# A change to a kernel

A Trainium2 kernel in raw Bass. Each change is traced through the code before it is run; then its result is given, and at the end why.

## The inputs

From the reference program:

~~~python
kernel_name = 'mk_decoder_postln_d4_seqx_r8_480f0d'
~~~

The reference program's inputs, by name, type and shape:

~~~text
x: float32 [8, 256, 256]
ctx_2048: float32 [8, 64, 256]
mask_BxS2_bk0: bool [8, 64]
L0_attn_W_qkv: float32 [768, 256]
L0_attn_b_qkv: float32 [768]
L0_attn_W_out: float32 [256, 256]
L0_attn_b_out: float32 [256]
L0_xattn_Wq: float32 [256, 256]
L0_xattn_bq: float32 [256]
L0_xattn_Wkv: float32 [256, 512]
L0_xattn_bkv: float32 [512]
L0_xattn_Wp: float32 [256, 256]
L0_xattn_bp: float32 [256]
L0_ffn_w1: float32 [704, 256]
L0_ffn_w2: float32 [704, 256]
L0_ffn_w3: float32 [256, 704]
L1_attn_w_qkv: float32 [5120, 256]
L1_attn_w_o: float32 [256, 2048]
L1_attn_q_norm_w: float32 [128]
L1_attn_q_norm_b: float32 [128]
L1_attn_k_norm_w: float32 [128]
L1_attn_k_norm_b: float32 [128]
L1_xattn_wq: float32 [256, 256]
L1_xattn_bq: float32 [256]
L1_xattn_wkv: float32 [512, 256]
L1_xattn_bkv: float32 [512]
L1_xattn_wp: float32 [256, 256]
L1_xattn_bp: float32 [256]
L1_ffn_w1: float32 [1024, 256]
L1_ffn_g1: float32 [256]
L1_ffn_w2: float32 [1024, 256]
L1_ffn_g2: float32 [256]
L1_ffn_w3: float32 [256, 1024]
L1_ffn_g3: float32 [1024]
L2_attn_Wq: float32 [256, 256]
L2_attn_Wk: float32 [256, 256]
L2_attn_Wv: float32 [256, 256]
L2_attn_Wo: float32 [256, 256]
L2_attn_rms_w: float32 [256]
L2_xattn_Wq: float32 [256, 256]
L2_xattn_Wg: float32 [256, 256]
L2_xattn_bg: float32 [256]
L2_xattn_Wkv: float32 [512, 256]
L2_xattn_Wo: float32 [256, 256]
L2_ffn_gate_w: float32 [1024, 256]
L2_ffn_gate_b: float32 [1024]
L2_ffn_val_w: float32 [1024, 256]
L2_ffn_val_b: float32 [1024]
L2_ffn_out_w: float32 [256, 1024]
L2_ffn_out_b: float32 [256]
L3_attn_Wq: float32 [256, 4096]
L3_attn_Wk: float32 [256, 512]
L3_attn_Wv: float32 [256, 512]
L3_attn_Wo: float32 [4096, 256]
L3_attn_q_norm_w: float32 [128]
L3_attn_k_norm_w: float32 [128]
L3_ffn_w_gate: float32 [1024, 256]
L3_ffn_w_up: float32 [1024, 256]
L3_ffn_w_down: float32 [256, 1024]
~~~

## The kernel

This version passes the check below. Parts that the changes do not touch are left out, as marked.

~~~python
from contextlib import ExitStack
import numpy as np
import concourse.bass as bass
from concourse import mybir
P = 128
SEQS = 8
TOK = 256
TT = TOK // P
DM = 256
KC = DM // P
CTX = 64
HEADS = 16
# ... lines 13 to 28 left out
ACT = mybir.ActivationFunctionType
AX = mybir.AxisListType
BLOBS = [
    ("L0A", [("w", (KC, 3 * DM)), ("wo", (KC, DM)), ("bqk", (2 * KC,)), ("bv", (DM,)), ("bo", (DM,)), ("par", (2,))]),
    ("L0X", [("wq", (KC, DM)), ("wk", (KC, DM)), ("wv", (KC, DM)), ("wp", (KC, DM)), ("bq", (DM,)), ("bk", (DM,)),
             ("bv", (KC,)), ("bp", (DM,))]),
    ("L0F", [("w1", (KC, F704)), ("w2", (KC, F704)), ("w3", (6, DM))]),
    ("L1A", [("wq", (KC, 2048)), ("wg", (KC, 2048)), ("wk", (KC, 512)), ("wv", (KC, 512)), ("wo", (16, DM)),
             ("gb", (4, WIDE)), ("gbs", (4, WIDE)), ("cs", (TT, 2, WIDE))]),
    ("L1X", [("wq", (KC, DM)), ("wp", (KC, DM)), ("wk", (KC, DM)), ("wv", (KC, DM)),
             ("bq", (KC,)), ("bk", (KC,)), ("bv", (DM,)), ("bp", (DM,)), ("hm", (HEADS // KC,)), ("um", (2,))]),
    ("L1F", [("w1", (KC, F1024)), ("w2", (KC, F1024)), ("w3", (8, DM)), ("g1", (DM,)), ("g2", (DM,)), ("g3", (F1024,))]),
    ("L2A", [("wqk", (KC, 512)), ("wv", (KC, DM)), ("wo", (PCH, DM)), ("rms", (PCH,)), ("cs", (TT, 2, DM)),
             ("qd", (HEADS,)), ("kd", (HEADS,)), ("dm", (HEADS, P)), ("hb", (P,))]),
    ("L2X", [("wq", (KC, DM)), ("wg", (KC, DM)), ("wk", (KC, DM)), ("wv", (KC, DM)), ("wo", (KC, DM)), ("bg", (DM,)),
             ("bd", (136,))]),
    ("L2F", [("w1", (KC, F1024)), ("w2", (KC, F1024)), ("w3", (8, DM)), ("b1", (F1024,)), ("b2", (F1024,)), ("b3", (DM,)),
             ("bm", (4,))]),
    ("L3A", [("wq", (KC, 4096)), ("wk", (KC, 512)), ("wv", (KC, 512)), ("wo", (32, DM)), ("gb", (4, WIDE)),
             ("gbs", (4, WIDE)), ("cs", (TT, 2, WIDE))]),
    ("L3X", [("cr", (SEQS, DM))]),
    ("L3F", [("w1", (KC, F1024)), ("w2", (KC, F1024)), ("w3", (8, DM)), ("h128", (P,))]),
]
CONSTS = [("ident", (P,)), ("causal", (P,)), ("cT", (KC, SEQS, CTX))]
def columns(shape):
    return int(np.prod(shape))
def width(entries):
    return sum(columns(s) for _, s in entries)
class Views(dict):
    def __init__(self, tile, entries):
        at = 0
        for name, shape in entries:
            n = columns(shape)
            ap = tile[:, at:at + n]
            if len(shape) == 2:
                ap = ap.rearrange("p (a b) -> p a b", a=shape[0])
            if len(shape) == 3:
                ap = ap.rearrange("p (a b c) -> p a b c", a=shape[0], b=shape[1])
            self[name] = ap
            at += n
class Counted:
    def __init__(self, eng, own):
        self.eng, self.own, self.count = eng, own, {}
    def __call__(self, ins, sem=None, free=False):
        sem = self.own if sem is None else sem
        ins.then_inc(sem, 1)
        self.count[id(sem)] = self.count.get(id(sem), 0) + 1
        if not free:
            self.eng.wait_ge(sem, self.count[id(sem)])
class Core:
    def __init__(self, nc, ctx):
        self.nc, self.ctx = nc, ctx
        big = max(width(e) for n, (_, e) in enumerate(BLOBS) if n % 2)
        small = max(width(e) for n, (_, e) in enumerate(BLOBS) if n % 2 == 0)
        self.region = [self.sb("weights_a", [P, small]), self.sb("weights_b", [P, big])]
        self.X = self.sb("X", [P, (SEQS + 2) * TT, DM])
        self.const = self.sb("const", [P, width(CONSTS)])
        self.k = Views(self.const, CONSTS)
        self.idb = self.sb("idb", [P, P], BF16)
        self.idh = self.sb("idh", [P, P], F16)
        self.causal = self.sb("causal_bf", [P, P], BF16)
        self.ones = self.sb("ones", [P, P])
        self.mhalf = self.sb("mhalf", [P, 16])
        self.eps = self.sb("eps", [P, 1])
        self.magic = self.sb("magic", [P, 1])
        self.mask = self.sb("mask", [P, SEQS * CTX // 4], U32)
        self.Xc = self.sb("Xc", [P, TT, DM])
        self.XT = self.sb("XT", [P, KC, TOK])
        self.R = self.sb("R", [P, TT, DM])
        self.On = self.sb("On", [P, TT, DM])
        self.oT = self.sb("oT", [P, KC, TOK])
        self.st = self.sb("st", [P, TT, 6])
        self.mv = self.sb("mv", [P, TT, 2])
        self.ve = self.sb("ve", [P, TT])
        self.rs = self.sb("rs", [P, TT])
        self.ps = ctx.enter_context(nc.psum_tensor("ps", [P, 8, 512], F32))
        self.loaded = [ctx.enter_context(nc.semaphore(f"loaded_{name}")) for name, _ in BLOBS]
    def sb(self, name, shape, dt=F32):
        return self.ctx.enter_context(self.nc.sbuf_tensor("s_" + name, shape, dt))
    def bank(self, n, dt=F32):
# ... lines 109 to 114 stand in the diff
        self.sems = []
        self.tag = BLOBS[n][0]
        self.w = Views(core.region[n % 2], BLOBS[n][1])
        self.loaded = core.loaded[n]
        (self.x_copied, self.xT_made, self.xT_ready, self.y_made, self.var_ready, self.rstd_ready,
         self.vec_step, self.on_ready, self.oT_made, self.oT_ready, self.y_read) = self.sem(
            "x_copied", "xT_made", "xT_ready", "y_made", "var_ready", "rstd_ready", "vec_step", "on_ready", "oT_made",
            "oT_ready", "y_read")
    def __enter__(self):
        return self
    def __exit__(self, *a):
        self.ctx.close()
    def sb(self, name, shape, dt=F32):
        return self.ctx.enter_context(self.nc.sbuf_tensor(f"{self.tag}_{name}", shape, dt))
    def sem(self, *names):
        new = [self.ctx.enter_context(self.nc.semaphore(f"{self.tag}_{name}")) for name in names]
        self.sems += new
        return new
    def clear(self):
        with self.nc.Block() as block:
            @block.gpsimd
            def _(pool):
                numbers = sorted(s.num for s in self.sems)
                first = numbers[0]
                for n, after in zip(numbers, numbers[1:] + [None]):
                    if after != n + 1:
                        pool.sem_clear(range(first, n + 1))
                        first = after
    def vec_take_x(self, v, i):
        c = self.core
        v(v.eng.tensor_copy(c.Xc[:], c.X[:, bass.ds((i + 1) * TT, TT), :]), self.x_copied)
    def pe_turn_x(self, pe, bank=0, t=0):
        c = self.core
        pe.wait_ge(self.x_copied, t + 1)
        xt = c.bank(bank).rearrange("p (k t) -> p k t", k=KC)
        for k in range(KC):
            for j in range(TT):
                last = pe.transpose(xt[:, k, j * P:(j + 1) * P], c.Xc[:, j, k * P:(k + 1) * P], c.k["ident"])
        last.then_inc(self.xT_made, 1)
    def pe_turn_rows(self, pe, bank=0, t=0):
        c = self.core
        if t:
            pe.wait_ge(self.xT_ready, t)
        xt = c.bank(bank).rearrange("p (k t) -> p k t", k=KC)
        for k in range(KC):
            for j in range(TT):
                last = pe.transpose(xt[:, k, j * P:(j + 1) * P], c.X[:, (t + 1) * TT + j, k * P:(k + 1) * P], c.k["ident"])
        last.then_inc(self.xT_made, 1)
    def act_xT(self, a, bank=0, t=0):
        c = self.core
        a.wait_ge(self.xT_made, t + 1)
        a.copy(c.XT[:], c.bank(bank).rearrange("p (k t) -> p k t", k=KC)).then_inc(self.xT_ready, 1)
    def pe_project_rows(self, pe, w, turn_bank=2, bank=1):
        pe.wait_ge(self.on_ready, TT)
        self.pe_turn_on(pe, turn_bank)
        self.pe_project_on(pe, w, bank)
    def pe_turn_on(self, pe, turn_bank=2):
        c = self.core
        o = c.bank(turn_bank).rearrange("p (k t) -> p k t", k=KC)
        for k in range(KC):
            for j in range(TT):
                last = pe.transpose(o[:, k, j * P:(j + 1) * P], c.On[:, j, k * P:(k + 1) * P], c.k["ident"])
        last.then_inc(self.oT_made, 1)
    def pe_project_on(self, pe, w, bank=1, t=0, tiles=range(TT)):
        c = self.core
        pe.wait_ge(self.oT_ready, t + 1)
        for j in tiles:
            last = project(pe, c.bank(bank)[:, j * DM:(j + 1) * DM], lambda k: c.oT[:, k, j * P:(j + 1) * P],
                           lambda k: w[:, k, :])
        if j == TT - 1:
            last.then_inc(self.y_made, 1)
    def act_oT(self, a, turn_bank=2, t=0):
        c = self.core
        a.wait_ge(self.oT_made, t + 1)
        a.copy(c.oT[:], c.bank(turn_bank).rearrange("p (k t) -> p k t", k=KC)).then_inc(self.oT_ready, 1)
    def vec_norm(self, v, i, bank, bias=None, apart=False):
        c = self.core
        e = v.eng
        e.wait_ge(self.y_made, 1)
        y = c.ps[:, bank:bank + TT, 0:DM] if apart else c.bank(bank).rearrange("p (j d) -> p j d", j=TT)
# ... lines 195 to 220 left out
    def vec_add_y(self, v, at, bank, bias, t=0):
# ... lines 222 to 257 left out
def over(ap, n):
    return ap.rearrange("p (o d) -> p o d", o=1).broadcast_to([ap.shape[0], n, ap.shape[1]])
def spread(ap, n):
    return ap.rearrange("p (h o) -> p h o", o=1).broadcast_to([ap.shape[0], ap.shape[1], n])
# ... lines 262 to 265 left out
def causal_scores(pe, c, bank, q, k, K=slice(0, P)):
    for j in range(TT):
# ... lines 268 to 270 left out
        last = pe.matmul(out[:, j * P:(j + 1) * P], c.idb[:], c.causal[:], start=False, stop=True)
# ... lines 272 to 276 left out
def sublayer_l0_attn(core, n, prefetch):
# ... lines 278 to 296 left out
    with Sublayer(core, n) as S:
# ... lines 298 to 387 left out
        with nc.Block() as block:
# ... lines 389 to 392 left out
            def _(pe):
                def scores(p):
# ... lines 395 to 405 left out
                    for x in range(2):
                        for j in range(TT):
                            last = pe.matmul(c.bank(2 * (p % 2) + x)[:, 2 * j * P:(2 * j + 1) * P], c.idb[:], c.causal[:], start=False,
# ... lines 409 to 525 left out
def sublayer_l0_cross(core, n, prefetch):
# ... lines 527 to 555 left out
    with Sublayer(core, n) as S:
# ... lines 557 to 587 left out
        def turn_rows(pe, bank, j):
            for ch in range(QCH):
                last = pe.transpose(c.bank(bank, BF16)[:, ch * P:(ch + 1) * P], rq[:, j, ch * P:(ch + 1) * P], c.idb[:])
# ... lines 591 to 919 left out
def sublayer_l0_ffn(core, n, prefetch):
# ... lines 921 to 924 left out
    with Sublayer(core, n) as S:
# ... lines 926 to 935 left out
        mean_pe, mean_act, mean_vec = mean_abs(S, parts, F704 * DM, tot, mean, flat(hT[:, 0])[:, 0:parts[2].shape[1]])
# ... lines 937 to 1073 left out
class TernaryWeights(Sublayer):
    def __init__(self, core, n, kind, scratch=None, junk=2):
        self.core, self.nc = core, core.nc
# ... lines 1077 to 1081 left out
        self.norms, self.biases = kind == "L1F", kind == "L2F"
# ... lines 1083 to 1093 left out
        if self.norms:
# ... lines 1095 to 1101 left out
    def pe_sums(self, pe, bank=0):
# ... lines 1103 to 1123 left out
    def act_magic(self, a, m):
        a.wait_ge(self.inv_ready, 1)
        if m == 2 and self.norms:
            a.wait_ge(self.last_sums_ready, 2)
        if self.norms:
# ... lines 1129 to 1142 left out
    def vec_sum(self, v):
        v.eng.wait_ge(self.loaded, 16)
        v(v.eng.tensor_reduce(self.tot[:, 0:1], self.parts[0], AX.X, ALU.add, apply_absolute_value=True), self.sums_ready, free=True)
        if not self.norms:
            v(v.eng.memset(self.nmagic[:], -MAGIC), free=True)
    def vec_scales(self, v):
# ... lines 1149 to 1151 left out
        if self.norms:
# ... lines 1153 to 1166 left out
    def vec_round(self, v, m, step):
        e, part = v.eng, self.parts[m]
        out = flat(self.Wb[m][:, 0:KC] if m < 2 else self.Wb[m][:])
        if self.norms:
# ... lines 1171 to 1186 left out
def sublayer_ternary_ffn(core, n, prefetch, kind, T=None):
# ... lines 1188 to 1190 left out
    norms, biases, hadamard = kind == "L1F", kind == "L2F", kind == "L3F"
    levels = 128.0 if hadamard else 127.0
    least = {"L1F": 1e-4, "L2F": 1e-5, "L3F": 1e-5}[kind]
    XQ = 2 if norms else 1
# ... lines 1195 to 1200 left out
    with Sublayer(core, n) as S:
# ... lines 1202 to 1206 left out
        if norms:
# ... lines 1208 to 1215 left out
        rq = S.sb("rq", [P, NT, 3]) if norms else rc
# ... lines 1217 to 1220 left out
        if norms:
# ... lines 1222 to 1227 left out
        if hadamard:
# ... lines 1229 to 1237 left out
        if norms:
            xsum_ready, xmean_ready, xrr_ready, hsum_ready, hmean_ready, hrr_ready = S.sem(
                "xsum_ready", "xmean_ready", "xrr_ready", "hsum_ready", "hmean_ready", "hrr_ready")
        if biases:
            xi_zeroed, rp_step, rp_ready, xb_ready, xb_used = S.sem(
                "xi_zeroed", "rp_step", "rp_ready", "xb_ready", "xb_used")
        if hadamard:
            u_ready, u_turned, uT_ready, had_made = S.sem("u_ready", "u_turned", "uT_ready", "had_made")
        hq_turned = S.sem("hq_turned_0", "hq_turned_1")
        def row(t):
            return c.X[:, TT + t, :]
        with nc.Block() as block:
            @block.sync
            def _(sp):
                prefetch(sp)
                for t in range(NT):
                    sp.wait_ge(hround_ready, t + 1)
                    if t >= 2:
                        sp.wait_ge(hiT_ready, t - 1)
                    sp.dma_start_transpose(out=hqT[:, t % 2, :].rearrange("p (c q) -> p c q", q=P), in_=hq[:, t % 2, :]).then_inc(
                        hq_turned[t % 2], 16)
                    if last_stage and t >= 7 and t % 2:
                        sp.wait_ge(rows_done, t - 5)
                        store(c, sp, (t - 7) // 2)
                if last_stage:
                    for i in range(SEQS - 3, SEQS):
                        sp.wait_ge(rows_done, TT * (i + 1))
                        store(c, sp, i)
            @block.tensor
            def _(pe):
                def turn_inputs(t):
                    pe.wait_ge(xi_ready, t + 1)
                    if biases:
                        pe.wait_ge(rp_ready, t + 1)
                    if t:
                        pe.wait_ge(xiT_ready, t)
                    o = c.bank(0, BF16)[:, 0:XQ * KX * P].rearrange("p (q k t) -> p q k t", q=XQ, k=KX)
                    for q in range(XQ):
                        for k in range(KX):
                            last = pe.transpose(o[:, q, k, :], xi[:, t % 2, q, k * P:(k + 1) * P], c.idb[:])
                    last.then_inc(xi_turned, 1)
                def gates(t, hf):
                    pe.wait_ge(xiT_ready, t + 1)
                    g = t * NH + hf
                    if g == 0:
                        pe.wait_ge(T.w_ready, 2)
                        if biases:
                            pe.wait_ge(T.brow_ready, 2)
                    if g >= 2:
                        pe.wait_ge(gu_used, g - 1)
                    for u in range(2):
                        last = project(pe, c.bank(1 + 2 * (g % 2) + u), lambda k: xiT[:, t % 2, u if norms else 0, k, :],
                                       lambda k: Wb[u][:, k, hf * 512:(hf + 1) * 512], KX)
                    last.then_inc(gu_made, 1)
                def turn_hidden(t):
                    pe.wait_ge(u_ready, t + 1)
                    if t:
                        pe.wait_ge(hround_ready, t)
                    for ch in range(FCH):
                        last = pe.transpose(c.bank(5 + ch // 4)[:, (ch % 4) * P:(ch % 4 + 1) * P],
                                            hb[:, t % 2, ch * P:(ch + 1) * P], c.k["ident"])
                        if ch % 4 == 3:
                            last.then_inc(u_turned, 1)
                def transform(t):
                    for ch in range(FCH):
                        if ch % 4 == 0:
                            pe.wait_ge(uT_ready, 2 * t + ch // 4 + 1)
                        last = pe.matmul(c.bank(5 + ch // 4)[:, (ch % 4) * P:(ch % 4 + 1) * P], uT[:, ch, :], w["h128"],
                                         start=True, stop=True)
                    last.then_inc(had_made, 1)
                def down(t):
                    pe.wait_ge(hiT_ready, t + 1)
                    if t:
                        pe.wait_ge(S.var_ready, t)
                    else:
                        pe.wait_ge(T.w_ready, 3)
                    project(pe, c.bank(7)[:, 0:DM], lambda k: hiT[:, t % 2, k * P:(k + 1) * P],
                            lambda k: Wb[2][:, k, :], FCH).then_inc(y_tile, 1)
                if made_here:
                    T.pe_sums(pe)
                for s in range(NT + LAG):
# ... lines 1319 to 1324 stand in the diff
                        turn_inputs(s)
                    if hadamard and 2 <= s < NT + 2:
                        transform(s - 2)
                    if s >= LAG:
# ... lines 1329 to 1334 stand in the diff
                    if t:
                        a.wait_ge(xsum_ready, t)
                    a.activation(xs[:], row(t), ACT.Square, accum_out=ss[:, t, 0:1]).then_inc(xsum_ready, 1)
                def silu(t, hf):
                    g = t * NH + hf
                    if g >= 2:
                        a.wait_ge(gu_used, g - 1)
                    a.wait_ge(gu_made, g + 1)
                    a.activation(gt[:, g % 2, :], c.bank(1 + 2 * (g % 2)), ACT.Silu,
                                 scale=f[:, t, 0:1]).then_inc(silu_ready, 1)
                def round_input(t):
                    a.wait_ge(xscale_ready, t + 1)
                    if t >= 2:
                        a.wait_ge(xi_ready, t - 1)
                    for q in range(XQ):
                        x = qx[:, q, :] if norms else row(t)
                        last = a.activation(xq[:, t % 2, q, :], x, ACT.Copy, scale=rq[:, t, q:q + 1])
                    last.then_inc(xround_ready, 1)
                def round_hidden(t):
                    a.wait_ge(hscale_ready, t + 1)
                    if hadamard:
                        x = c.ps[:, 5:7, :].rearrange("p a b -> p (a b)")
                    else:
                        x = qh[:] if norms else h[:, t % HB, :]
                    if t >= 2:
                        a.wait_ge(hq_turned[t % 2], 16 * (t // 2))
                    a.activation(hq[:, t % 2, :], x, ACT.Copy, scale=rq[:, t, 2:3]).then_inc(hround_ready, 1)
                def norm(t):
                    a.wait_ge(shift_ready, t + 1)
                    a.activation(row(t), c.R[:, t % 2, :], ACT.Identity, bias=shift[:, t % 2:t % 2 + 1],
                                 scale=c.rs[:, t % 2:t % 2 + 1]).then_inc(rows_done, 1)
                if norms:
                    square_input(0)
                if made_here:
                    T.act_sum(a, 2)
                    T.act_sum(a, 1)
                    T.act_logs(a)
                    T.act_magic(a, 0)
                for s in range(NT + LAG + 1):
                    if GL <= s < NT + GL:
                        silu(s - GL, 0)
                        silu(s - GL, 1)
                    if norms and s + 1 < NT:
                        square_input(s + 1)
                    if s < NT:
                        round_input(s)
                    if biases and s > LAG:
                        norm(s - LAG - 1)
                    if made_here and s == 0:
                        T.act_magic(a, 1)
                    if GL + 2 <= s < NT + GL + 2:
                        round_hidden(s - GL - 2)
                    if hadamard and 2 <= s < NT + 2:
                        for x in range(2):
                            a.wait_ge(u_turned, 2 * (s - 2) + x + 1)
                            a.copy(flat(uT[:, 4 * x:4 * x + 4, :]), c.bank(5 + x)).then_inc(uT_ready, 1)
                    if s < NT:
                        a.wait_ge(xi_turned, s + 1)
                        a.copy(xiT[:, s % 2, :, :, :].rearrange("p q k t -> p (q k t)"),
                               c.bank(0, BF16)[:, 0:XQ * KX * P]).then_inc(xiT_ready, 1)
                    if norms and s == 0:
                        T.act_magic(a, 2)
                    if GL + 3 <= s < NT + GL + 3 and not hadamard:
                        t = s - GL - 3
                        a.wait_ge(hq_turned[t % 2], 16 * (t // 2 + 1))
                        if t >= 2:
                            a.wait_ge(y_tile, t - 1)
                        a.copy(hiT[:, t % 2, :], hqT[:, t % 2, :]).then_inc(hiT_ready, 1)
                    if norms and 1 <= s <= NT:
                        a.wait_ge(gu_used, s * NH)
                        if s > 1:
                            a.wait_ge(hsum_ready, s - 1)
                        a.activation(hs[:], h[:, (s - 1) % HB, :], ACT.Square,
                                     accum_out=ss[:, s - 1, 1:2]).then_inc(hsum_ready, 1)
            @block.vector
            def _(eng):
                v = Counted(eng, S.vec_step)
                def input_mean(t):
                    eng.wait_ge(xsum_ready, t + 1)
                    v(eng.tensor_scalar(ms[:, t, 0:1], ss[:, t, 0:1], 1.0 / DM, 1e-8, ALU.mult, ALU.add), xmean_ready)
                def input_factor(t):
                    b_ = am2[:, t, 0:XQ] if norms else am2[:, t, 0:1].to_broadcast([P, 2])
                    v(eng.tensor_tensor(f[:, t, 0:2], b_, wsc[:, 0:2], ALU.mult))
                def scale_input(t):
                    last = XQ - 1
                    if norms:
# ... lines 1421 to 1430 left out
                    v(eng.reciprocal(rc[:, t, 0:XQ], am2[:, t, 0:XQ]), None if norms else xscale_ready, free=not norms)
                    if norms:
# ... lines 1433 to 1435 left out
                def quantize_input(t):
# ... lines 1437 to 1443 left out
                    v(eng.tensor_scalar(o, x, levels - 1.0 if hadamard else levels, None, ALU.min), xi_ready, free=True)
# ... lines 1445 to 1465 left out
                def scale_and_add(s):
                    t, o = s - GL - 1, s - LAG
                    hidden, output = 0 <= t < NT, 0 <= o < NT
                    if hidden:
                        x = h[:, t % HB, :]
                        a_, b_, r_ = (y[:, t, 2:3] for y in (am, am2, rc))
                        if norms:
# ... lines 1473 to 1476 left out
                        elif hadamard:
# ... lines 1478 to 1490 left out
                    if hidden and norms:
# ... lines 1492 to 1497 left out
                    if hidden:
                        v(eng.reciprocal(r_, b_), None if norms else hscale_ready, free=not norms)
                        if norms:
# ... lines 1501 to 1516 left out
                if norms:
# ... lines 1518 to 1525 left out
                for s in range(NT + LAG + 1):
# ... lines 1527 to 1529 left out
                    if norms and 2 <= s < NT + 2:
                        hidden_mean(s - 2)
                    if norms and s + 1 < NT:
# ... lines 1533 to 1539 left out
                    if norms and s == 2:
                        T.vec_round(v, 2, 2)
                    if hadamard and 1 <= s <= NT:
                        across_chunks(s - 1)
                    if hadamard and 4 <= s < NT + 4:
# ... lines 1545 to 1549 left out
            def _(g):
# ... lines 1551 to 1554 left out
                def inverse_scales(t):
# ... lines 1556 to 1562 left out
                    for a_ in range(3):
                        src = rp[:, a_ % 2, :]
                        wide = src.rearrange("p (u o) -> p u o", o=1).broadcast_to([P, 2, 3])
# ... lines 1566 to 1577 left out
                if norms:
                    power(0, 0, xmean_ready, xrr_ready)
                for s in range(NT + LAG):
# ... lines 1581 to 1584 left out
                    if norms and 2 <= s < NT + 2:
                        power(s - 2, 1, hmean_ready, hrr_ready)
                    if norms and s + 1 < NT:
# ... lines 1588 to 1598 left out
def sublayer_l1_cross(core, n, prefetch):
# ... lines 1600 to 1605 left out
    with Sublayer(core, n) as S:
# ... lines 1607 to 1761 left out
        with nc.Block() as block:
# ... lines 1763 to 1847 left out
            def _(eng):
# ... lines 1849 to 1857 left out
                def outputs(b):
# ... lines 1859 to 1862 left out
                    for j in range(TT):
                        o = c.bank(1 + j)[:, 0:PAIRS * VW].rearrange("p (g c) -> p g c", g=PAIRS)
                        v(eng.reciprocal(ri[:], o[:, :, 2 * DH:]))
                        v(eng.tensor_tensor(Ob[:, j, :].rearrange("p (g u d) -> p g u d", u=2, d=DH),
                                            o[:, :, 0:2 * DH].rearrange("p g (u d) -> p g u d", u=2),
                                            ri[:].rearrange("p g (u o) -> p g u o", o=1).broadcast_to([P, PAIRS, 2, DH]),
# ... lines 1869 to 1924 left out
    before = {(i, g): tasks[k - 1][1:] if k else None for k, (_, i, g) in enumerate(tasks)}
# ... lines 1926 to 2735 left out
                    for j in range(TT):
                        o_ = c.bank(3 + j)[:, 0:KC * CW].rearrange("p (f d) -> p f d", f=KC)
                        v(eng.tensor_scalar(den[:, j, :].rearrange("p (f h) -> p f h", f=KC), o_[:, :, P:CW], 1e-6, 2.0,
                                            ALU.add, ALU.mult), free=j == 0)
                    v(eng.reciprocal(z[:], den[:]))
                    for j in range(TT):
                        o_ = c.bank(3 + j)[:, 0:KC * CW].rearrange("p (f d) -> p f d", f=KC)
                        for f in range(KC):
                            v(eng.tensor_tensor(heads_of(O[:, j, f * P:(f + 1) * P], HC), heads_of(o_[:, f, 0:P], HC),
                                                spread(z[:, j, f * HC:(f + 1) * HC], DH), ALU.mult), free=j * KC + f < 3)
                    eng.wait_ge(g_ready, t + 1)
                    if t:
                        eng.wait_ge(S.oT_made, t)
                    v(eng.scalar_tensor_tensor(out=c.On[:], in0=gt[:, t % 2], scalar=1.0, in1=O[:], op0=ALU.add, op1=ALU.mult),
                      S.on_ready, free=True)
                for s in range(NS + 4):
                    t = s - 1
                    if 0 <= t < NS:
                        eng.wait_ge(q_made, t + 1)
                        v(eng.tensor_scalar(qm[:], c.bank(1), 0.0, None, ALU.min), q_min, free=True)
                    if s >= 4:
                        S.vec_norm_scale(v, s - 3, s - 4)
                    if 0 <= t < NS:
                        eng.wait_ge(g_made, t + 1)
                        v(eng.tensor_tensor(gt[:, t % 2], c.bank(2).rearrange("p (j d) -> p j d", j=TT), over(w["bg"], TT),
                                            ALU.add), g_sum, free=True)
                    if 0 <= s - 2 < NS:
                        outputs(s - 2)
                    if 0 <= t < NS:
                        eng.wait_ge(q_exp, t + 1)
                        v(eng.scalar_tensor_tensor(out=qf[:], in0=c.bank(1), scalar=0.0, in1=qe[:], op0=ALU.max, op1=ALU.add),
                          q_ready, free=True)
                    if 0 <= s - 3 < NS:
                        eng.wait_ge(S.y_made, s - 2)
                        v(eng.tensor_tensor(c.R[:], c.X[:, bass.ds((s - 2) * TT, TT), :],
                                            c.bank(6).rearrange("p (j d) -> p j d", j=TT), ALU.add), S.y_read)
                        S.vec_norm_stats(v)
                    if s == 1:
                        T.vec_sum(v)
                    if s == 3:
                        T.vec_scales(v)
                        T.vec_round(v, 0, 0)
                    if s in (4, 5):
                        T.vec_bias_rest(v, s - 4)
                    if s in (6, 7):
                        T.vec_round(v, 0, s - 5)
                    if s == 8:
                        T.vec_round(v, 1, 1)
                        T.vec_round(v, 1, 2)
                    if s == 9:
                        T.vec_round(v, 2, 2)
            @block.gpsimd
            def _(g):
                for t in range(NS):
                    S.pool_rstd(g, t)
        S.clear()
def sublayer_l3_cross(core, n, prefetch, T):
    nc, c = core.nc, core
    NS = SEQS
    with Sublayer(core, n) as S:
        w = S.w
        mk = S.sb("mk", [P, SEQS * CTX])
        mn = S.sb("mn", [P, SEQS * CTX])
        valid = S.sb("valid", [P, SEQS])
        sc = S.sb("sc", [P, TT, CTX])
        pr = S.sb("pr", [P, TT, CTX])
        pT = S.sb("pT", [CTX, TT, P])
        nmx, sm, ri = (S.sb(x, [P, 2, TT]) for x in ("negmax", "sums", "rsums"))
        scores_made, max_ready, exp_ready, turned, turned_ready = S.sem(
            "scores_made", "max_ready", "exp_ready", "turned", "turned_ready")
        with nc.Block() as block:
            @block.sync
            def _(sp):
                prefetch(sp)
            @block.tensor
            def _(pe):
                for s in range(NS + 2):
                    t = s - 2
                    if t >= 0:
                        pe.wait_ge(exp_ready, TT * (t + 1))
# ... lines 2816 to 2821 stand in the diff
                        if t:
                            pe.wait_ge(max_ready, t)
                        for j in range(TT):
                            last = project(pe, c.bank(1)[:, j * CTX:(j + 1) * CTX], lambda k: c.XT[:, k, j * P:(j + 1) * P],
                                           lambda k: c.k["cT"][:, k, t, :])
                        last.then_inc(scores_made, 1)
                    if s == 5:
# ... lines 2829 to 2834 stand in the diff
                        if t:
                            pe.wait_ge(S.y_read, TT * t)
                        else:
                            pe.wait_ge(S.loaded, 16)
                        for j in range(TT):
# ... lines 2840 to 2845 stand in the diff
                    t = s - 2
                    if t >= 0:
                        a.wait_ge(turned, t + 1)
                        if t:
                            a.wait_ge(S.y_made, t)
                        a.copy(pT[:].rearrange("p j t -> p (j t)"), c.bank(2)[0:CTX, 0:TOK]).then_inc(turned_ready, 1)
                    if s < NS:
                        S.act_xT(a, t=s)
                    t = s - 1
                    if 0 <= t < NS:
                        a.wait_ge(max_ready, t + 1)
                        for j in range(TT):
                            a.activation(pr[:, j, :], sc[:, j, :], ACT.Exp, bias=nmx[:, t % 2, j:j + 1],
                                         accum_out=sm[:, t % 2, j:j + 1]).then_inc(exp_ready, 1)
                    if s in (3, 4):
                        T.act_sum(a, 5 - s)
                    if s in (6, 7):
                        T.act_magic(a, s - 5)
                    if s == 8:
                        T.act_round_last(a)
                T.act_warm(a)
            @block.vector
            def _(eng):
                v = Counted(eng, S.vec_step)
                v(eng.tensor_copy(mk[:], c.mask[:].bitcast(U8)))
                v(eng.tensor_scalar(mn[:], mk[:], -NEG, NEG, ALU.mult, ALU.add))
                v(eng.tensor_reduce(valid[:], heads_of(mk[:], SEQS), AX.X, ALU.max))
                v(eng.tensor_scalar(mk[:], mk[:], float(DM) ** -0.5, None, ALU.mult))
                for s in range(NS + 3):
                    if s >= 3:
                        S.vec_norm_scale(v, s - 2, s - 3)
                    t = s - 1
                    if 0 <= t < NS:
                        masks = [heads_of(m_[:], SEQS)[:, t, :] for m_ in (mk, mn)]
                        eng.wait_ge(scores_made, t + 1)
                        if t:
                            eng.wait_ge(exp_ready, TT * t)
                        s_ = c.bank(1)[:, 0:TT * CTX].rearrange("p (j m) -> p j m", j=TT)
                        v(eng.tensor_tensor(sc[:], s_, over(masks[0], TT), ALU.mult))
                        v(eng.tensor_tensor(sc[:], sc[:], over(masks[1], TT), ALU.add))
                        v(eng.tensor_reduce(nmx[:, t % 2, :], sc[:], AX.X, ALU.max, negate=True), max_ready)
                    t = s - 2
                    if 0 <= t < NS:
                        eng.wait_ge(exp_ready, TT * (t + 1))
                        v(eng.reciprocal(ri[:, t % 2, :], sm[:, t % 2, :]))
                        v(eng.tensor_scalar(ri[:, t % 2, :], ri[:, t % 2, :], valid[:, bass.ds(t, 1)], None, ALU.mult))
                        eng.wait_ge(S.y_made, t + 1)
                        for j in range(TT):
                            v(eng.scalar_tensor_tensor(out=c.R[:, j, :], in0=c.bank(3)[:, j * DM:(j + 1) * DM],
                                                       scalar=ri[:, t % 2, j:j + 1], in1=c.X[:, (t + 1) * TT + j, :],
                                                       op0=ALU.mult, op1=ALU.add), S.y_read)
                        S.vec_norm_stats(v)
                    if s == 3:
                        T.vec_sum(v)
                    if s == 5:
                        T.vec_scales(v)
                        T.vec_round(v, 0, 0)
                    if s in (6, 7):
                        T.vec_round(v, 0, s - 5)
                    if s == 8:
                        T.vec_round(v, 1, 1)
                        T.vec_round(v, 1, 2)
                    if s == 9:
                        T.vec_round(v, 2, 2)
            @block.gpsimd
            def _(g):
                for t in range(NS):
                    S.pool_rstd(g, t)
        S.clear()
def ternary(kind):
    return lambda core, n, prefetch: sublayer_ternary_ffn(core, n, prefetch, kind)
def cross_and_ternary(cross, kind, scratch=False):
    def run(core, n, prefetch, prefetch_next):
        at = width(BLOBS[n][1])
        with TernaryWeights(core, n + 1, kind, core.region[n % 2][:, at:] if scratch else None) as T:
            cross(core, n, prefetch, T)
            sublayer_ternary_ffn(core, n + 1, prefetch_next, kind, T)
    return run
def grouped(kind):
    return lambda core, n, prefetch: sublayer_grouped_attn(core, n, prefetch, kind)
# ... lines 2926 to 2932 left out
def build(nc, x, mask, const, blobs, out):
    ctx = ExitStack()
    with ctx:
        core = Core(nc, ctx)
        x_loaded = ctx.enter_context(nc.semaphore("x_loaded"))
        made = ctx.enter_context(nc.semaphore("made"))
        core.x_rest = ctx.enter_context(nc.semaphore("x_rest"))
        core.stored = ctx.enter_context(nc.semaphore("stored"))
        core.out = out.rearrange("b (t p) d -> p (b t) d", p=P)
# ... lines 2942 to 2945 left out
        with nc.Block() as block:
# ... lines 2947 to 2965 left out
            def _(v):
                v.wait_ge(x_loaded, 32)
                v.tensor_copy(core.idb[:], core.k["ident"])
# ... lines 2969 to 2985 left out
def _kxn(w):
    return w.reshape(w.shape[0] // P, P, w.shape[1]).transpose(1, 0, 2)
def _rows(b):
    return np.broadcast_to(b.reshape(1, -1), (P, b.size))
# ... lines 2990 to 2996 left out
def _pad_heads(w):
    z = np.zeros(w.shape[:-1] + (HEADS, PAD), w.dtype)
    z[..., :DH] = w.reshape(w.shape[:-1] + (HEADS, DH))
    return z.reshape(w.shape[:-1] + (HEADS * PAD,))
def _layout(a):
# ... lines 3002 to 3021 left out
    def turn_halves(m, heads):
        return m.reshape(m.shape[0], heads, WIDE)[:, :, halves].reshape(m.shape[0], heads * WIDE)
# ... lines 3024 to 3063 left out
    while had.shape[0] < P:
# ... lines 3065 to 3068 left out
def kernel(**inputs):
# ... lines 3070 to 3075 left out
    arrays["mask"] = np.ascontiguousarray(np.broadcast_to(m, (P, m.shape[1])))
# ... lines 3077 to 3080 left out
    def blob(entries, part):
        flat = [np.asarray(part[name]).reshape(P, -1) if name in part else np.zeros((P, columns(shape)), np.float32)
                for name, shape in entries]
        for f, (name, shape) in zip(flat, entries):
            assert f.shape[1] == columns(shape), (name, f.shape, shape)
# ... lines 3086 to 3090 left out
    aps = {k: nc.dram_tensor(k, v.shape, mybir.dt.from_np(v.dtype), kind="ExternalInput").ap() for k, v in arrays.items()}
# ... lines 3092 to 3095 left out
~~~

## The check

Each version is built for the chip and then run in the instruction-level simulator with its race detector on. The run must end, and the outputs must be finite and agree with the reference within bounds. A version can fail by a data race, a semaphore race, a deadlock, NaN or inf, wrong values, a read of memory that it has not written, or a refusal by the build. The simulator fills memory that was never written with NaN and refuses most reads of bytes that still belong to an earlier tile.

## Change 1, to the kernel above

~~~diff
--- before.py
+++ after.py
@@ -109,6 +109,12 @@
         b = self.ps[:, n, :]
         return b if dt is F32 else b.bitcast(dt)
 class Sublayer:
+    def pe_idle_work(self, pe, out, n):
+        c = self.core
+        width_ = out.shape[-1]
+        rhs = c.idb[:].rearrange("p (o d) -> p o d", o=1).broadcast_to([P, width_ // P, P])
+        for _ in range(n):
+            pe.matmul(out.rearrange("p (o d) -> p o d", d=P), c.idb[:], rhs, start=True, stop=True)
     def __init__(self, core, n):
         self.core, self.nc = core, core.nc
         self.ctx = ExitStack()
@@ -1319,6 +1325,10 @@
                     if GL <= s < NT + GL:
                         gates(s - GL, 0)
                         gates(s - GL, 1)
+                    if norms:
+                        S.pe_idle_work(pe, c.bank(5), 8)
+                    if hadamard:
+                        S.pe_idle_work(pe, c.bank(0)[:, 2 * P:4 * P], 4)
                     if hadamard and 2 <= s < NT + 2:
                         turn_hidden(s - 2)
                     if hadamard and s < NT:
@@ -1329,6 +1339,10 @@
                         down(s - LAG)
                     if not hadamard and s < NT:
                         turn_inputs(s)
+                    if norms:
+                        S.pe_idle_work(pe, c.bank(5), 8)
+                    if hadamard:
+                        S.pe_idle_work(pe, c.bank(0)[:, 2 * P:4 * P], 4)
             @block.scalar
             def _(a):
                 def square_input(t):
@@ -2816,6 +2830,7 @@
                         for j in range(TT):
                             last = pe.transpose(c.bank(2)[0:CTX, j * P:(j + 1) * P], pr[:, j, :], c.k["ident"])
                         last.then_inc(turned, 1)
+                        S.pe_idle_work(pe, c.bank(6), 2)
                     t = s - 1
                     if 0 <= t < NS:
                         pe.wait_ge(S.xT_ready, t + 1)
@@ -2829,6 +2844,7 @@
                         T.pe_sums(pe, 7)
                     if s < NS:
                         S.pe_turn_rows(pe, t=s)
+                    S.pe_idle_work(pe, c.bank(6), 3)
                     t = s - 2
                     if t >= 0:
                         pe.wait_ge(turned_ready, t + 1)
@@ -2840,6 +2856,7 @@
                             last = pe.matmul(c.bank(3)[:, j * DM:(j + 1) * DM], pT[:, j, :], w["cr"][0:CTX, t, :],
                                              start=True, stop=True)
                         last.then_inc(S.y_made, 1)
+                    S.pe_idle_work(pe, c.bank(6), 3)
             @block.scalar
             def _(a):
                 for s in range(NS + 2):
~~~

### Trace

1. The diff, hunk by hunk.
 - Hunk 1 adds `Sublayer.pe_idle_work(pe, out, n)`: n matmuls of `c.idb` against a broadcast of `c.idb`, `start=True, stop=True`, into `out`. No semaphore is waited on or incremented.
 - Hunk 2 (ternary FFN, PE loop, after the gates): `norms` writes all of bank 5, 8 times; `hadamard` writes fp32 columns 256..511 of bank 0, 4 times.
 - Hunk 3 (end of the same loop body): the same two calls again.
 - Hunk 4 (`sublayer_l3_cross`, after the `turned` increment): bank 6, 2 matmuls.
 - Hunk 5 (after `pe_turn_rows`): bank 6, 3 matmuls.
 - Hunk 6 (after the `y_made` increment): bank 6, 3 matmuls.

2. Is the helper itself legal? `c.idb` is `[P, P]` BF16 in SBUF, so the stationary operand is 128x128. `rhs` is viewed `p (o d) -> p o d` with o=1 and broadcast to `[P, width_ // P, P]`. For a full bank `width_` = 512, giving `[128, 4, 128]`, 512 moving columns. For `c.bank(0)[:, 2 * P:4 * P]` `width_` = 256, giving `[128, 2, 128]`. The output is split with d=P to the same shape. It is fp32 and stays within one 2 KiB bank: 512*4 = 2048 bytes, or bytes 1024..2047. The function `over` uses the same rearrange and broadcast chain. The operands fit the one-bank limit.

3. Are the operand bytes written? `core.idb` is filled by `v.tensor_copy(core.idb[:], core.k["ident"])` in the Block of `build`, and `turn_inputs` already uses `c.idb[:]` as the identity operand. The data is finite and the products are the identity, so no NaN arises there. The method stands on `Sublayer`, and `S` is a `Sublayer` in both functions, so the name resolves.

4. `norms`, bank 5: does any other engine touch it? `turn_inputs` uses `c.bank(0, BF16)` and the ACT copy reads that bank. `gates` writes `c.bank(1 + 2 * (g % 2) + u)`: g=0 gives 1 and 2, g=1 gives 3 and 4. `silu` reads banks 1 and 3. `down` writes bank 7. `turn_hidden` and `transform` use banks 5 and 6, but are called only under `hadamard`. In `round_hidden` the read `c.ps[:, 5:7, :]` is also under `hadamard`; with `norms`, x is `qh[:]`. `T.pe_sums(pe)` starts at bank 0; its body is left out, though its other calls, with bank 7, the last bank, leave no room for a following bank. No printed reader or writer meets bank 5, so this part closes on the printed lines.

5. L3 cross, bank 6. Trip s=0: `pe_turn_rows` writes bank 0, then 3 matmuls go to bank 6, and 3 more at the end of the body. Trip s=2: pr is transposed into bank 2, `turned` rises, 2 matmuls go to bank 6, scores for t=1 go to bank 1, rows for s=2 to bank 0, and y for t=0 to bank 3. At s=5 `T.pe_sums(pe, 7)` uses bank 7. At s=9 the last y goes to bank 3. On the printed lines, ACT reads banks 0 and 2; DVE reads banks 1 and 3. Nobody printed touches bank 6. The increments are attached to the transposes and matmuls before the idle work, so no count changes. This closes.

6. `hadamard`, bank 0: do the idle bytes overlap the transposed input? `XQ = 2 if norms else 1` gives 1 here. The used span is `c.bank(0, BF16)[:, 0:XQ * KX * P]`. The definition of KX is left out; with the 256-wide input, 2 chunks give 256 bf16 elements, bytes 0..511. The idle matmuls take bytes 1024..2047. Bytes are disjoint, so no value is overwritten directly. `start=True` clears written-bits over the whole bank, but only transposes use the lower part, and they do not accumulate; the data stay.

7. Disjoint bytes do not settle PSUM. The Trainium skill (PSUM — Partial Sum Buffer) says that TensorE writing and ScalarE reading the same bank and 32-partition quadrant at once is a collision even at disjoint columns, is not arbitrated, and must be guarded by bank rather than address. So the question is whether a wait separates the idle matmuls from ACT's read of bank 0.

8. Trip s=0 for L3F. The gates for a later tile cannot precede their input: `gates(t, .)` waits `xiT_ready >= t + 1`, so GL is at least 1 if the passing loop is to progress, since `xiT_ready` comes after `turn_inputs(0)`. The first idle call, at the top of s=0, writes bank 0 before any ACT read of it in this Block. Next `turn_inputs(0)` waits `xi_ready >= 1`, transposes into bank 0, and its last transpose raises `xi_turned` to 1. `transform` needs s >= 2. `down` needs s >= LAG, and it waits for hidden data that needs gates first, so it does not run at s=0. `turn_inputs` at the `not hadamard` line is skipped. Then the new line runs: `S.pe_idle_work(pe, c.bank(0)[:, 2 * P:4 * P], 4)`, four 256-column matmuls, with no wait before it.

9. On ACT at s=0, after `round_input(0)`: `a.wait_ge(xi_turned, s + 1)`, then `a.copy(xiT[:, s % 2, ...], c.bank(0, BF16)[:, 0:XQ * KX * P])` incrementing `xiT_ready`. The wait is satisfied by the last transpose, which is exactly what precedes the idle matmuls. ACT's read and PE's four writes therefore both become free at the same event. Does PE hold anything that follows ACT's copy? The wait `xiT_ready >= t` stands in `turn_inputs(1)`, after both idle groups: the one ending s=0 and, unless gates run at s=1, the one opening s=1. So no wait orders those writes after the copy, and they come after the transpose rather than before it. All 128 partitions are involved on both sides, so every quadrant is shared.

10. Middle trip, for example s=5: `turn_inputs(5)` raises `xi_turned` to 6. `transform(3)` then waits `uT_ready`, which ACT increments in its own trip 5, since `2 <= s` copies `uT` for s-2=3. In ACT's order that `uT` copy precedes the `xiT` copy of the same trip. So passing `uT_ready` proves only that ACT has reached the point just before reading bank 0, not that it has finished. `down` waits `hiT_ready` for an older tile, which does not cover it either. The idle group at the end of the body is again unordered with `xiT_ready` = 6.

11. Last trips: for s >= NT no `turn_inputs` runs. Idle groups at s = NT follow the last copy only if a `gates` call waited for it; later ones are harmless to bank 0 readers.

12. Does the passing code rely on same-bank overlap of this kind? `turn_hidden` increments `u_turned` only at `ch % 4 == 3`, at the end of each bank, and `transform` waits `uT_ready` per bank before it writes bank 5 or 6. Gates wait `gu_used` before reusing their banks. The printed code separates engines by bank, which the new half-bank write does not.

13. Weighing. Deadlock closes, since nothing new waits. Semaphore counts are unchanged. Operands, shapes and initial contents are legal. Banks 5 and 6 are unshared where used. The remaining fault is the bank 0 idle work in the Hadamard FFN: TensorE writes the upper half while ScalarE copies the lower half, with no order from s=0 onward. The forecast is a PSUM bank conflict reported as a data race; the residual doubt is whether the detector compares banks or only bytes.

Verdict before the run: it fails with a data race (chance of passing: 24 in 100).

### Result

The version failed with a data race.

~~~text
PsumBankConflict: PSUM bank conflict (core 0): Activation READ(ps) and the earlier PE WRITE(ps) both use PSUM bank 0, partitions 0-31, and nothing orders them: the earlier instruction is PE instruction #11720 and engine Activation is only synchronized with PE instructions through #11716.
Prior Instruction I-42544 :  PE Matmult out=[dt.float32@ps_set+256:[[4096, 128], [1, 256]]] in=[dt.bfloat16@s_idb_set:[[128, 128], [0, 2], [1, 128]], dt.bfloat16@s_idb_set:[[128, 128], [1, 128]]] start_tensor_calc=True stop_tensor_calc=True tile_size=(128, 128) tile_position=(0, 0) 
Current Instruction I-43440 : ACT TensorCopy wait:S[L3F_xi_turned]>=1 out=[dt.bfloat16@L3F_xiT_set:[[512, 128], [1, 256]]] in=[dt.bfloat16@ps_set:[[8192, 128], [1, 256]]]  update:S[L3F_xiT_ready]++1
~~~

## Trying a fix

Step 9 found it: PE #11720 is an idle matmul at `ps_set+256`, while ACT's bank 0 copy waits only for `L3F_xi_turned` >= 1, hence PE through #11716. The closing group must first wait until `xiT_ready` counts this trip's copy; that also covers the next opening group.

~~~diff
--- before.py
+++ after.py
@@ -1343,4 +1343,5 @@
                         S.pe_idle_work(pe, c.bank(5), 8)
                     if hadamard:
+                        pe.wait_ge(xiT_ready, min(s + 1, NT))
                         S.pe_idle_work(pe, c.bank(0)[:, 2 * P:4 * P], 4)
             @block.scalar
~~~

Every bank 0 idle group after the first then follows ACT's latest copy and precedes the next transpose, whose `xi_turned` orders the next read. The count stops at NT, so the last trips can pass. ACT's copy in trip s needs `u_turned` and `xi_turned` from the same PE trip, both already issued; if GL is likely 1, `gates(s)` waits for the same count next. A left-out reader of bank 0 or a left-out dependence is the remaining risk. Chance of passing: 90 in 100.

The patched version passed the check.

The run confirms that one wait before the closing group is enough in the simulator; the patched version was not run on a chip. It cures the fault and keeps every added call. It gives up the overlap of the closing group with ACT's `xiT` copy. The `GL` of 1 named before the patched run is a guess at a left-out line; step 8 of the trace says only that `GL` is at least 1. Another place, not tried here, is inside `turn_inputs`, between its `xiT_ready` wait and its transposes.

## Why change 1 failed

The rule is that PSUM accesses of two engines must be ordered by bank and quadrant, not by address. It is in the message ("nothing orders them") and in the Trainium skill's PSUM page. Before the change, `turn_inputs` protected bank 0: it waited for ACT's previous copy before its transposes wrote there.

On a chip. A run would also go wrong if the two overlap: the page says a ScalarE read against a TensorE write collides even at disjoint columns, and the reader mostly gets wrong data.

The trace in hindsight. The forecast was right, and step 9 decided it. Step 11 is too strict with its "only if a `gates` call waited": at s = NT `transform(NT - 2)` waits on `uT_ready`, which ACT raises in its trip NT, after its last `xiT` copy, so the closing group there follows that copy in ACT's program order without any `gates` wait. Step 6 supplied KX by a guess of "2 chunks"; the 256 bf16 elements of the read, 512 bytes, agree. Step 4 rested on the left-out body of `pe_sums`, step 8 on an unprinted `GL` and `LAG`. The doubt in step 13, whether the detector compares banks or only bytes, is settled: banks. The patched version keeps the bank 5 and bank 6 idle work and passes, so steps 4 and 5 hold in the simulator. The message shows only the pair at s=0, so it neither confirms nor refutes the conflicts at later trips in step 10.

To carry over. When filler matmuls are added into an unused part of a PSUM bank, check every other engine's access to that whole bank and quadrant: a wait met by an earlier PE instruction does not order PE's later writes against the reader it releases.
